# A change to a kernel

A Trainium2 kernel in raw Bass. Each change is traced through the code before it is run; then its result is given, and at the end why.

## The inputs

From the reference program:

~~~python
kernel_name = 'mk_rec_standalone_d1_rec_r8_b08e5a'
~~~

The reference program's inputs, by name, type and shape:

~~~text
r_dense_inputs: float32 [2048, 13]
r_sparse_inputs: int32 [2048, 26]
L0_rec_tables: float32 [26, 12500, 32]
L0_rec_w_z: float32 [26, 32, 256]
L0_rec_w_p: float32 [26, 26, 256]
L0_rec_l_b: float32 [256]
L0_rec_W1: float32 [269, 128]
L0_rec_b1: float32 [128]
L0_rec_Wf: float32 [128, 1]
L0_rec_bf: float32 [1]
~~~

## The kernel

This version passes the check below.

~~~python
from contextlib import ExitStack
import concourse.bass as bass
from concourse import mybir
F32 = mybir.dt.float32
I32 = mybir.dt.int32
U32 = mybir.dt.uint32
ALU = mybir.AluOpType
ACT = mybir.ActivationFunctionType
AX = mybir.AxisListType
P = 128
Q = 32
BANK = 512
DMA = 16
WHOLE = ([(0, 4), (4, 8), (8, 12), (12, 14), (14, 16)] + [(f, f + 1) for f in range(16, 26)],
         [(0, 4), (4, 8), (8, 10), (10, 12), (12, 13), (13, 14)] + [(f, f + 1) for f in range(14, 26)])
FINE = [(0, 4), (4, 6), (6, 8), (8, 10), (10, 12)] + [(f, f + 1) for f in range(12, 26)]
STEPS = [(g, 0, 4) + WHOLE for g in range(3)]
STEPS += [(3, 0, 4, FINE, FINE)]
PAIRS = 351
def pnn_kernel(nc, dense, sparse, tables, w_z, w_low, w_high, l_b, W1, b1, Wf, bf, out):
    BATCH, NF = sparse.shape
    ND = dense.shape[1]
    _, VOCAB, E = tables.shape
    NP, H = w_low.shape
    H1 = W1.shape[1]
    TILES = BATCH // P
    PER = P // E
    CH = (NF + PER - 1) // PER
    LAST = NF - PER * (CH - 1)
    HALVES = H // P
    QUADS = P // Q
    K = BANK // P
    ROUNDS = TILES // K
    FIRST_TILES = K
    LAST_STEP = len(STEPS) - 1
    UNITS_TO = [sum(len(step[3]) for step in STEPS[:i]) for i in range(len(STEPS) + 1)]
    STAGES_TO = [sum(len(step[4]) for step in STEPS[:i]) for i in range(len(STEPS) + 1)]
    MOVED = CH - 1
    BLOCKS = 3
    PLACES = 3
    BLOCK = PLACES * Q
    LATE = LAST * E
    EARLY = NP - (P - LATE)
    TAIL = BLOCKS
    PAIR_MOVES = [(0, 2), (2, 3), (TAIL, TAIL + 1)]
    NPM = len(PAIR_MOVES)
    COPIES = 3
    POOL_STAGE = len(STEPS[LAST_STEP][4]) - 2
    POOL_TILES = (STEPS[LAST_STEP][2] - STEPS[LAST_STEP][1]) // 2
    PART = BANK // 2
    PRODS = 4
    def pairs_before(g):
        return g * (g + 1) // 2
    def stage_pairs(i, s):
        first, end = STEPS[i][4][s]
        return pairs_before(end) - pairs_before(first)
    def chunk_fields(j):
        return LAST if j == CH - 1 else PER
    def chunk_rows(j):
        return E * chunk_fields(j)
    def unit_of(i, f):
        return next(u for u, (first, end) in enumerate(STEPS[i][3]) if first <= f < end)
    def pair_move_of(c):
        return next(m for m, (first, end) in enumerate(PAIR_MOVES) if first <= c < end)
    def block_rows(c):
        return min(EARLY - BLOCK * c, BLOCK) if c < TAIL else P
    def is_first(i):
        return i == 0 or STEPS[i - 1][0] < STEPS[i][0]
    def is_last(i):
        return i == LAST_STEP or STEPS[i + 1][0] > STEPS[i][0]
    def last_step(g):
        return next(i for i in range(len(STEPS)) if STEPS[i][0] == g and is_last(i))
    def stage_of(i, f):
        return next(s for s, (first, end) in enumerate(STEPS[i][4]) if first <= f < end)
    NPAIRS = pairs_before(NF)
    MOST = max((k1 - k0) * stage_pairs(i, s) for i, (g, k0, k1, units, stages) in enumerate(STEPS) for s in range(len(stages)))
    assert E == Q and PER == QUADS and BATCH % (P * K) == 0 and ND <= Q and H1 == P
    assert NPAIRS == NP == PAIRS and BLOCK * (BLOCKS - 1) < EARLY <= BLOCK * BLOCKS and LATE == 2 * Q
    assert all(units[-1][1] == stages[-1][1] == NF for g, k0, k1, units, stages in STEPS)
    table_rows = tables.rearrange("f v e -> (f v) e")
    with ExitStack() as ctx:
        def sb(name, shape, dt=F32):
            return ctx.enter_context(nc.sbuf_tensor(name, shape, dt))
        def ps(name, shape):
            return ctx.enter_context(nc.psum_tensor(name, shape, F32))
        def sem(name):
            return ctx.enter_context(nc.semaphore(name))
        raw = sb("raw", [P, TILES, NF], I32)
        wrap = sb("wrap", [P, TILES, NF])
        bounded = sb("bounded", [P, TILES, NF])
        field_start = sb("field_start", [P, NF], I32)
        which = sb("which", [P, TILES, NF], U32)
        ident = sb("ident", [P, P])
        dense_in = sb("dense_in", [P, TILES, Q])
        dense_T = sb("dense_T", [ND, ROUNDS, QUADS, K, Q])
        wz = sb("wz", [P, MOVED, H])
        w_pair = sb("w_pair", [P, TAIL + 1, H])
        w_back = sb("w_back", [P, TAIL + 1, H])
        w1 = sb("w1", [P, HALVES, H1])
        w1_dense = sb("w1_dense", [ND, H1])
        wf = sb("wf", [H1, 1])
        lb_col = sb("lb_col", [P, HALVES])
        b1_col = sb("b1_col", [H1, 1])
        bf_one = sb("bf_one", [1, 1])
        rows = sb("rows", [P, 2, K, NF, E])
        field_rows = sb("field_rows", [P, MOVED, QUADS, K, Q])
        prod = sb("prod", [P, PRODS, MOST * E])
        pairs = sb("pairs", [P, K, NP])
        pairs_T = sb("pairs_T", [P, TAIL + 1, K, PLACES, Q])
        pair_rows = sb("pair_rows", [P, TAIL + 1, QUADS, K, Q])
        hidden0 = sb("hidden0", [P, HALVES, BANK])
        hidden1 = sb("hidden1", [H1, BANK])
        scores = sb("scores", [1, BATCH])
        ps_copy = ps("ps_copy", [P, COPIES, BANK])
        ps_h0 = ps("ps_h0", [P, HALVES, BANK])
        ps_h1 = ps("ps_h1", [P, BANK])
        ps_end = ps("ps_end", [P, BANK])
        ps_turn = ps("ps_turn", [P, K, P])
        raw_in = sem("raw_in")
        rest_in = sem("rest_in")
        dense_loaded = sem("dense_loaded")
        wz_in = sem("wz_in")
        w_pair_in = sem("w_pair_in")
        mlp_in = sem("mlp_in")
        start_made = sem("start_made")
        ident_zero = sem("ident_zero")
        ident_made = sem("ident_made")
        wrap_made = sem("wrap_made")
        bounded_made = sem("bounded_made")
        which_made = sem("which_made")
        dense_zeroed = sem("dense_zeroed")
        w_pair_made = sem("w_pair_made")
        dense_turned = sem("dense_turned")
        dense_made = sem("dense_made")
        landed = [[sem(f"landed_{i}_{u}") for u in range(len(step[3]))] for i, step in enumerate(STEPS)]
        copied = sem("copied")
        multiplied = sem("multiplied")
        summed = sem("summed")
        pool_multiplied = sem("pool_multiplied")
        pool_added = sem("pool_added")
        pool_summed = sem("pool_summed")
        rows_turned = sem("rows_turned")
        rows_laid = sem("rows_laid")
        pairs_turned = sem("pairs_turned")
        pairs_laid = sem("pairs_laid")
        tail_turned = sem("tail_turned")
        lz_summed = sem("lz_summed")
        lp_summed = sem("lp_summed")
        hidden0_made = sem("hidden0_made")
        half_summed = sem("half_summed")
        half_made = sem("half_made")
        part_made = sem("part_made")
        h1_summed = sem("h1_summed")
        hidden1_made = sem("hidden1_made")
        logit_made = sem("logit_made")
        scored = sem("scored")
        stored = sem("stored")
        MLP_LOADS = 6
        PAIR_END = [BLOCK * PAIR_MOVES[0][1], BLOCK * PAIR_MOVES[1][1], NP]
        FIELD_END = [next(g for g in range(NF) if pairs_before(g + 1) >= end) for end in PAIR_END]
        def copies(i, u):
            g, k0, k1, units, stages = STEPS[i]
            first, end = units[u]
            return ps_copy[:, (UNITS_TO[i] + u) % COPIES, 0:(end - first) * (k1 - k0) * E]\
                .rearrange("p (f k e) -> p f k e", k=k1 - k0, e=E)
        def products(i, s):
            g, k0, k1, units, stages = STEPS[i]
            return prod[:, (STAGES_TO[i] + s) % PRODS, 0:(k1 - k0) * stage_pairs(i, s) * E]\
                .rearrange("p (k n e) -> p k n e", k=k1 - k0, e=E)
        def has_landed(engine, i, u):
            g, k0, k1, units, stages = STEPS[i]
            engine.wait_ge(landed[i][u], DMA * (k1 - k0) * (units[u][1] - units[u][0]))
        block = ctx.enter_context(nc.Block())
        @block.sync
        def _(sp):
            indices = sparse.rearrange("(p t) f -> p t f", t=TILES)
            sp.dma_start(raw[:, 0:FIRST_TILES, :], indices[:, 0:FIRST_TILES, :]).then_inc(raw_in, DMA)
            sp.dma_start(raw[:, FIRST_TILES:, :], indices[:, FIRST_TILES:, :]).then_inc(rest_in, DMA)
            sp.wait_ge(dense_zeroed, 1)
            sp.dma_start(dense_in[:, :, 0:ND], dense.rearrange("(p t) d -> p t d", t=TILES)).then_inc(dense_loaded, DMA)
            wz_rows = w_z.rearrange("f e h -> (f e) h")
            sp.dma_start(wz[:, :, :], wz_rows[0:MOVED * P, :].rearrange("(j p) h -> p j h", p=P)).then_inc(wz_in, DMA)
            sp.dma_start(w_pair[0:LATE, TAIL, :], wz_rows[MOVED * P:, :]).then_inc(wz_in, DMA)
            for w, w_dram in ((w_pair, w_low), (w_back, w_high)):
                sp.dma_start(w[0:BLOCK, 0:BLOCKS, :], w_dram[0:BLOCK * BLOCKS, :].rearrange("(c p) h -> p c h", p=BLOCK))\
                    .then_inc(w_pair_in, DMA)
                sp.dma_start(w[LATE:P, TAIL, :], w_dram[EARLY:NP, :]).then_inc(w_pair_in, DMA)
            sp.dma_start(w1[:, :, :], W1[0:H, :].rearrange("(c p) n -> p c n", p=P)).then_inc(mlp_in, DMA)
            sp.dma_start(w1_dense[:, :], W1[H:H + ND, :]).then_inc(mlp_in, DMA)
            sp.dma_start(wf[:, :], Wf[:, :]).then_inc(mlp_in, DMA)
            with nc.allow_non_contiguous_dma(reason="bias columns, a few hundred values"):
                sp.dma_start(lb_col[:, :], l_b.rearrange("(c p) -> p c", p=P)).then_inc(mlp_in, DMA)
                sp.dma_start(b1_col[:, :], b1.rearrange("(p o) -> p o", o=1)).then_inc(mlp_in, DMA)
            sp.dma_start(bf_one[:, :], bf.rearrange("(p o) -> p o", o=1)).then_inc(mlp_in, DMA)
            sp.wait_ge(scored, ROUNDS + 1)
            sp.dma_start(out.rearrange("b o -> o b"), scores[:, :]).then_inc(stored, DMA)
            sp.wait_ge(stored, DMA)
        @block.gpsimd
        def _(pool):
            nc.gpsimd.iota(field_start[:, :], pattern=[[VOCAB, NF]], base=0, channel_multiplier=0)\
                .then_inc(start_made, 1)
            nc.gpsimd.memset(ident[:, :], 0.0).then_inc(ident_zero, 1)
            pool.wait_ge(ident_zero, 1)
            nc.gpsimd.affine_select(out=ident[:, :], in_=ident[:, :], compare_op=ALU.not_equal, fill=1.0, base=0,
                                    pattern=[[-1, P]], channel_multiplier=1).then_inc(ident_made, 1)
            for i, (g, k0, k1, units, stages) in enumerate(STEPS):
                if i == 0:
                    pool.wait_ge(which_made, 1)
                if i == 1:
                    pool.wait_ge(which_made, 2)
                if g >= 2 and is_first(i):
                    pool.wait_ge(multiplied, STAGES_TO[last_step(g - 2) + 1])
                    pool.wait_ge(rows_turned, CH * (last_step(g - 2) + 1))
                for f in range(NF):
                    for k in range(k0, k1):
                        t = K * g + k
                        nc.gpsimd.indirect_dma_start(
                            rows[:, g % 2, k, f, :], None, table_rows,
                            bass.IndirectOffsetOnAxis(ap=which[:, t, f:f + 1], axis=0),
                        ).then_inc(landed[i][unit_of(i, f)], DMA)
            i = LAST_STEP
            group, k0, k1, units, stages = STEPS[i]
            for s in range(POOL_STAGE, len(stages)):
                low = 0 if s < len(stages) - 1 else k1 - k0 - POOL_TILES
                first, end = stages[s]
                has_landed(pool, i, unit_of(i, end - 1))
                pool.wait_ge(summed, STAGES_TO[i] + s - PRODS + 1)
                for g in range(first, end):
                    at = pairs_before(g) - pairs_before(first)
                    own = rows[:, group % 2, k0 + low:k1, g, :].rearrange("p k (o e) -> p k o e", o=1)
                    ins = nc.gpsimd.tensor_tensor(products(i, s)[:, low:, at:at + g + 1, :],
                                                  own.broadcast_to([P, k1 - k0 - low, g + 1, E]),
                                                  rows[:, group % 2, k0 + low:k1, 0:g + 1, :], ALU.mult)
                ins.then_inc(pool_multiplied, 1)
            low = k1 - k0 - POOL_TILES
            part = products(i, len(stages) - 1)[:, low:, :, :]
            for added, wide in enumerate((E // 2, E // 4, E // 8, E // 16)):
                if added:
                    pool.wait_ge(pool_added, added)
                else:
                    pool.wait_ge(pool_multiplied, len(stages) - POOL_STAGE)
                nc.gpsimd.tensor_tensor(part[:, :, :, 0:wide], part[:, :, :, 0:wide], part[:, :, :, wide:2 * wide],
                                        ALU.add).then_inc(pool_added, 1)
            pool.wait_ge(pool_added, 4)
            nc.gpsimd.tensor_tensor(pairs[:, k0 + low:k1, pairs_before(NF - 1):].rearrange("p k (n o) -> p k n o", o=1),
                                    part[:, :, :, 0:1], part[:, :, :, 1:2], ALU.add).then_inc(pool_summed, 1)
        @block.vector
        def _(dve):
            def indices(n, first, end):
                part = (slice(None), slice(first, end), slice(None))
                nc.vector.tensor_scalar(wrap[part], raw[part], 0.0, float(VOCAB), ALU.is_lt, ALU.mult)\
                    .then_inc(wrap_made, 1)
                dve.wait_ge(wrap_made, n)
                nc.vector.scalar_tensor_tensor(out=bounded[part], in0=raw[part], scalar=float(VOCAB - 1),
                                               in1=wrap[part], op0=ALU.min, op1=ALU.add).then_inc(bounded_made, 1)
                dve.wait_ge(bounded_made, n)
                starts = field_start[:, :].rearrange("p (o f) -> p o f", o=1).broadcast_to([P, end - first, NF])
                nc.vector.scalar_tensor_tensor(out=which[part], in0=bounded[part], scalar=0.0, in1=starts,
                                               op0=ALU.max, op1=ALU.add).then_inc(which_made, 1)
            def multiply(i, s):
                group, k0, k1, units, stages = STEPS[i]
                n = STAGES_TO[i] + s
                first, end = stages[s]
                shared = i == LAST_STEP and s == len(stages) - 1
                dve.wait_ge(copied, UNITS_TO[i] + unit_of(i, end - 1) + 1 - (len(stages) - 1 - POOL_STAGE if shared else 0))
                if n >= PRODS:
                    dve.wait_ge(summed, n - PRODS + 1)
                k1 -= POOL_TILES if shared else 0
                for g in range(first, end):
                    u = unit_of(i, g)
                    own = copies(i, u)[:, g - units[u][0], 0:k1 - k0, :].rearrange("p k (o e) -> p k o e", o=1)
                    at = pairs_before(g) - pairs_before(first)
                    ins = nc.vector.tensor_tensor(products(i, s)[:, 0:k1 - k0, at:at + g + 1, :],
                                                  own.broadcast_to([P, k1 - k0, g + 1, E]),
                                                  rows[:, group % 2, k0:k1, 0:g + 1, :], ALU.mult)
                ins.then_inc(multiplied, 1)
            def add_up(i, s):
                group, k0, k1, units, stages = STEPS[i]
                n = STAGES_TO[i] + s
                first, end = (pairs_before(g) for g in stages[s])
                tiles = k1 - k0
                if i == LAST_STEP and s == len(stages) - 1:
                    dve.wait_ge(multiplied, STAGES_TO[i] + POOL_STAGE + 1)
                    tiles -= POOL_TILES
                elif i == LAST_STEP and s >= POOL_STAGE:
                    dve.wait_ge(pool_multiplied, s - POOL_STAGE + 1)
                else:
                    dve.wait_ge(multiplied, n + 1)
                if group and is_first(i) and s == 0:
                    dve.wait_ge(pairs_turned, NPM * i)
                    dve.wait_ge(tail_turned, i)
                nc.vector.tensor_reduce(pairs[:, k0:k0 + tiles, first:end], products(i, s)[:, 0:tiles, :, :], AX.X, ALU.add)\
                    .then_inc(summed, 1)
            def turn_pairs(i, m):
                group, k0, k1, units, stages = STEPS[i]
                first, end = PAIR_MOVES[m]
                dve.wait_ge(summed, STAGES_TO[i] + stage_of(i, FIELD_END[m]) + 1)
                if i == LAST_STEP and m == NPM - 1:
                    dve.wait_ge(pool_summed, 1)
                if group and is_first(i):
                    dve.wait_ge(pairs_laid, NPM * (group - 1) + m + 1)
                if first < TAIL:
                    nc.vector.transpose(pairs_T[:, first:end, k0:k1, :, :].rearrange("p c k u b -> p k c (u b)"),
                                        pairs[:, k0:k1, BLOCK * first:BLOCK * end].rearrange("p k (c x) -> p k c x", x=BLOCK))\
                        .then_inc(pairs_turned, 1)
                else:
                    nc.vector.transpose(pairs_T[:, TAIL, k0:k1, 0:LAST, :].rearrange("p k u b -> p k (u b)"),
                                        pairs[:, k0:k1, EARLY:NP]).then_inc(pairs_turned, 1)
            def lay_tail(i):
                group, k0, k1, units, stages = STEPS[i]
                if group and is_first(i):
                    dve.wait_ge(lp_summed, (TAIL + 1) * group)
                for u in range(LAST):
                    for q in range(QUADS // 2):
                        ins = nc.vector.transpose(pair_rows[LATE + Q * u:LATE + Q * (u + 1), TAIL, q, k0:k1, :],
                                                  pairs[Q * q:Q * (q + 1), k0:k1, EARLY + Q * u:EARLY + Q * (u + 1)])
                ins.then_inc(tail_turned, 1)
            def make_hidden0_half(r):
                dve.wait_ge(half_summed, HALVES)
                nc.vector.tensor_scalar(hidden0[:, 1, :], ps_h0[:, 1, :], lb_col[:, 1:2], 0.0, ALU.add, ALU.max)\
                    .then_inc(half_made, 1)
            def make_hidden1_part():
                dve.wait_ge(h1_summed, ROUNDS + 1)
                dve.wait_ge(logit_made, ROUNDS - 1)
                nc.vector.tensor_scalar(hidden1[:, PART:], ps_end[:, 0:PART], b1_col[:, 0:1], 0.0, ALU.add, ALU.max)\
                    .then_inc(part_made, 1)
            dve.wait_ge(raw_in, DMA)
            dve.wait_ge(start_made, 1)
            indices(1, 0, FIRST_TILES)
            nc.vector.memset(dense_in[:, :, :], 0.0).then_inc(dense_zeroed, 1)
            dve.wait_ge(rest_in, DMA)
            indices(2, FIRST_TILES, TILES)
            dve.wait_ge(dense_turned, 1)
            for u in range(K):
                ins = nc.vector.tensor_scalar(dense_T[:, :, :, u, :],
                                              ps_end[Q * u:Q * u + ND, :].rearrange("d (r q b) -> d r q b", q=QUADS, b=Q),
                                              0.0, None, ALU.max)
            ins.then_inc(dense_made, 1)
            dve.wait_ge(w_pair_in, 4 * DMA)
            nc.vector.tensor_tensor(w_pair[0:BLOCK, 0:BLOCKS, :], w_pair[0:BLOCK, 0:BLOCKS, :],
                                    w_back[0:BLOCK, 0:BLOCKS, :], ALU.add)
            nc.vector.tensor_tensor(w_pair[LATE:P, TAIL, :], w_pair[LATE:P, TAIL, :], w_back[LATE:P, TAIL, :], ALU.add)\
                .then_inc(w_pair_made, 1)
            for i, (g, k0, k1, units, stages) in enumerate(STEPS):
                for s in range(len(stages) + 1):
                    if s < len(stages) and (i < LAST_STEP or s < POOL_STAGE or s == len(stages) - 1):
                        multiply(i, s)
                    if s:
                        add_up(i, s - 1)
                        for m in range(NPM):
                            if stage_of(i, FIELD_END[m]) == s - 1:
                                turn_pairs(i, m)
                lay_tail(i)
            make_hidden0_half(ROUNDS - 1)
            make_hidden1_part()
        @block.scalar
        def _(act):
            def copy_fields(i, u):
                g, k0, k1, units, stages = STEPS[i]
                first, end = units[u]
                n = UNITS_TO[i] + u - COPIES
                if n >= 0:
                    before = next(b for b in range(len(STEPS)) if n < UNITS_TO[b + 1])
                    last = STEPS[before][3][n - UNITS_TO[before]][1] - 1
                    act.wait_ge(multiplied, STAGES_TO[before] + stage_of(before, last) + 1)
                has_landed(act, i, u)
                nc.scalar.copy(copies(i, u), rows[:, g % 2, k0:k1, first:end, :].rearrange("p k f e -> p f k e")).then_inc(copied, 1)
            def lay_rows(i, j):
                g, k0, k1, units, stages = STEPS[i]
                n = chunk_rows(j)
                act.wait_ge(rows_turned, CH * i + j + 1)
                if g and is_first(i):
                    if j < MOVED:
                        act.wait_ge(lz_summed, MOVED * (g - 1) + j + 1)
                    else:
                        act.wait_ge(lp_summed, (TAIL + 1) * g)
                places = field_rows[0:n, j, :, k0:k1, :] if j < MOVED else pair_rows[0:n, TAIL, :, k0:k1, :]
                nc.scalar.copy(places, ps_turn[0:n, k0:k1, :].rearrange("p k (q b) -> p q k b", b=Q)).then_inc(rows_laid, 1)
            def lay_pairs(r, m, u):
                first, end = PAIR_MOVES[m]
                if u == 0:
                    act.wait_ge(pairs_turned, NPM * last_step(r) + m + 1)
                    if r:
                        act.wait_ge(lp_summed, (TAIL + 1) * (r - 1) + end)
                for q in range(QUADS):
                    ins = nc.scalar.copy(pair_rows[Q * u:Q * (u + 1), first:end, q, :, :],
                                         pairs_T[Q * q:Q * (q + 1), first:end, :, u, :])
                if u == PLACES - 1:
                    ins.then_inc(pairs_laid, 1)
            def lay_last_pairs(i):
                g, k0, k1, units, stages = STEPS[i]
                act.wait_ge(pairs_turned, NPM * (i + 1))
                if g and is_first(i):
                    act.wait_ge(lp_summed, (TAIL + 1) * g)
                for u in range(LAST):
                    for q in range(QUADS // 2, QUADS):
                        ins = nc.scalar.copy(pair_rows[LATE + Q * u:LATE + Q * (u + 1), TAIL, q, k0:k1, :],
                                             pairs_T[Q * q:Q * (q + 1), TAIL, k0:k1, u, :])
                ins.then_inc(pairs_laid, 1)
            def make_hidden0(r):
                if r == 0:
                    act.wait_ge(mlp_in, DMA * MLP_LOADS)
                else:
                    act.wait_ge(h1_summed, r)
                if r < ROUNDS - 1:
                    act.wait_ge(lp_summed, (TAIL + 1) * (r + 1))
                else:
                    act.wait_ge(half_summed, 1)
                for h in range(HALVES if r < ROUNDS - 1 else 1):
                    nc.scalar.activation(hidden0[:, h, :], ps_h0[:, h, :], ACT.Relu, bias=lb_col[:, h:h + 1])\
                        .then_inc(hidden0_made, 1)
            def make_hidden1(r):
                act.wait_ge(h1_summed, r + 1)
                if r:
                    act.wait_ge(logit_made, r)
                columns = slice(0, PART if r == ROUNDS - 1 else BANK)
                nc.scalar.activation(hidden1[:, columns], ps_h1[:, columns], ACT.Relu, bias=b1_col[:, 0:1])\
                    .then_inc(hidden1_made, 1)
            def make_scores(r):
                act.wait_ge(logit_made, r + 1)
                places = scores[:, :].rearrange("o (q b t) -> o q t b", q=QUADS, t=TILES)[:, :, K * r:K * (r + 1), :]
                nc.scalar.activation(places, ps_end[0:1, :].rearrange("o (q t b) -> o q t b", q=QUADS, b=Q), ACT.Sigmoid,
                                     bias=bf_one[:, 0:1]).then_inc(scored, 1)
            def make_scores_part(p):
                act.wait_ge(logit_made, ROUNDS + p)
                half = QUADS // 2
                places = scores[:, :].rearrange("o (q b t) -> o q t b", q=QUADS, t=TILES)\
                    [:, half * p:half * (p + 1), K * (ROUNDS - 1):, :]
                nc.scalar.activation(places, ps_copy[0:1, p, 0:PART].rearrange("o (q t b) -> o q t b", q=half, b=Q), ACT.Sigmoid,
                                     bias=bf_one[:, 0:1]).then_inc(scored, 1)
            for i, (g, k0, k1, units, stages) in enumerate(STEPS):
                laid = 0
                for u, (first, end) in enumerate(units):
                    if i < LAST_STEP or first < stages[POOL_STAGE][0] or end == NF:
                        copy_fields(i, u)
                    if i and u == 0:
                        lay_last_pairs(i - 1)
                    if g and is_first(i):
                        if u == 0:
                            make_hidden0(g - 1)
                        if u == 1:
                            make_hidden1(g - 1)
                        if u == 2:
                            make_scores(g - 1)
                    while PER * laid + chunk_fields(laid) <= first:
                        lay_rows(i, laid)
                        laid += 1
                    if is_last(i) and 22 <= first < 25:
                        lay_pairs(g, 0, first - 22)
                for j in range(laid, CH):
                    lay_rows(i, j)
                if is_last(i):
                    for u in range(PLACES):
                        lay_pairs(g, 1, u)
            lay_last_pairs(LAST_STEP)
            make_hidden0(ROUNDS - 1)
            make_hidden1(ROUNDS - 1)
            for p in range(HALVES):
                make_scores_part(p)
        @block.tensor
        def _(pe):
            pe.wait_ge(ident_made, 1)
            pe.wait_ge(dense_loaded, DMA)
            for g in range(TILES // QUADS):
                ins = nc.tensor.transpose(ps_end[:, g * P:(g + 1) * P],
                                          dense_in[:, QUADS * g:QUADS * (g + 1), :].rearrange("p t d -> p (t d)"),
                                          ident[:, :])
            ins.then_inc(dense_turned, 1)
            pe.wait_ge(dense_made, 1)
            def turn_rows(i, j):
                g, k0, k1, units, stages = STEPS[i]
                n = chunk_fields(j)
                for u in range(unit_of(i, PER * j), unit_of(i, PER * j + n - 1) + 1):
                    has_landed(pe, i, u)
                if i or j:
                    pe.wait_ge(rows_laid, CH * i + j)
                for k in range(k0, k1):
                    ins = nc.tensor.transpose(ps_turn[0:E * n, k, :],
                                              rows[:, g % 2, k, PER * j:PER * j + n, :].rearrange("p f e -> p (f e)"),
                                              ident[:, :])
                ins.then_inc(rows_turned, 1)
            def sum_lz(r, j):
                if r == 0 and j == 0:
                    pe.wait_ge(wz_in, DMA * 2)
                if r and j == 0:
                    pe.wait_ge(hidden0_made, HALVES * r)
                pe.wait_ge(rows_laid, CH * last_step(r) + j + 1)
                for h in range(HALVES):
                    ins = nc.tensor.matmul(ps_h0[:, h, :], wz[:, j, h * P:(h + 1) * P],
                                           field_rows[:, j, :, :, :].rearrange("p q t b -> p (q t b)"),
                                           start=(j == 0), stop=False)
                ins.then_inc(lz_summed, 1)
            def sum_lp(r, c):
                if r == 0 and c == 0:
                    pe.wait_ge(w_pair_made, 1)
                pe.wait_ge(pairs_laid, NPM * r + pair_move_of(c) + 1)
                if c == TAIL:
                    pe.wait_ge(rows_laid, CH * (last_step(r) + 1))
                    pe.wait_ge(tail_turned, last_step(r) + 1)
                n = block_rows(c)
                for h in range(HALVES):
                    ins = nc.tensor.matmul(ps_h0[:, h, :], w_pair[0:n, c, h * P:(h + 1) * P],
                                           pair_rows[0:n, c, :, :, :].rearrange("p q t b -> p (q t b)"),
                                           start=False, stop=(c == TAIL))
                    if r == ROUNDS - 1 and c == TAIL:
                        ins.then_inc(half_summed, 1)
                if r < ROUNDS - 1 or c < TAIL:
                    ins.then_inc(lp_summed, 1)
            def sum_dense(r):
                if r == 0:
                    pe.wait_ge(mlp_in, DMA * MLP_LOADS)
                else:
                    pe.wait_ge(hidden1_made, r)
                columns = dense_T[:, r, :, :, :].rearrange("d q t b -> d (q t b)")
                if r < ROUNDS - 1:
                    nc.tensor.matmul(ps_h1[:, :], w1_dense[:, :], columns, start=True, stop=False)
                else:
                    pe.wait_ge(scored, r)
                    nc.tensor.matmul(ps_h1[:, 0:PART], w1_dense[:, :], columns[:, 0:PART], start=True, stop=False)
                    nc.tensor.matmul(ps_end[:, 0:PART], w1_dense[:, :], columns[:, PART:], start=True, stop=False)
            def sum_h1(r):
                for h in range(HALVES):
                    pe.wait_ge(hidden0_made, HALVES * r + h + 1)
                    ins = nc.tensor.matmul(ps_h1[:, :], w1[:, h, :], hidden0[:, h, :], start=False, stop=(h == HALVES - 1))
                ins.then_inc(h1_summed, 1)
            def sum_h1_parts():
                for h in range(HALVES):
                    if h:
                        pe.wait_ge(half_made, 1)
                    else:
                        pe.wait_ge(hidden0_made, HALVES * (ROUNDS - 1) + 1)
                    for p in range(HALVES):
                        bank = ps_end if p else ps_h1
                        ins = nc.tensor.matmul(bank[:, 0:PART], w1[:, h, :], hidden0[:, h, PART * p:PART * (p + 1)],
                                               start=False, stop=(h == HALVES - 1))
                        if h == HALVES - 1:
                            ins.then_inc(h1_summed, 1)
            def sum_logit_part(p):
                if p:
                    pe.wait_ge(part_made, 1)
                else:
                    pe.wait_ge(hidden1_made, ROUNDS)
                    pe.wait_ge(multiplied, STAGES_TO[LAST_STEP + 1] - 1)
                nc.tensor.matmul(ps_copy[0:1, p, 0:PART], wf[:, :], hidden1[:, PART * p:PART * (p + 1)], start=True, stop=True)\
                    .then_inc(logit_made, 1)
            def sum_logit(r):
                pe.wait_ge(hidden1_made, r + 1)
                if r:
                    pe.wait_ge(scored, r)
                nc.tensor.matmul(ps_end[0:1, :], wf[:, :], hidden1[:, :], start=True, stop=True).then_inc(logit_made, 1)
            for i, (r, k0, k1, units, stages) in enumerate(STEPS):
                if not is_last(i):
                    for j in range(CH):
                        turn_rows(i, j)
                    continue
                for j in range(MOVED):
                    turn_rows(i, j)
                    if j:
                        sum_lz(r, j - 1)
                    if j == 2:
                        sum_dense(r)
                for c in range(*PAIR_MOVES[0]):
                    sum_lp(r, c)
                turn_rows(i, MOVED)
                sum_lz(r, MOVED - 1)
                for c in range(*PAIR_MOVES[1]):
                    sum_lp(r, c)
                sum_lp(r, TAIL)
                if r < ROUNDS - 1:
                    sum_h1(r)
                    sum_logit(r)
            sum_h1_parts()
            for p in range(HALVES):
                sum_logit_part(p)
_INS = ['r_dense_inputs', 'r_sparse_inputs', 'L0_rec_tables', 'L0_rec_w_z', 'w_low', 'w_high', 'L0_rec_l_b',
        'L0_rec_W1', 'L0_rec_b1', 'L0_rec_Wf', 'L0_rec_bf']
def kernel(**inputs):
    import numpy as _np
    import concourse.bacc as _bacc
    from concourse import mybir as _mybir
    from concourse.bass_utils import run_bass_kernel_spmd as _run
    w_p = _np.asarray(inputs['L0_rec_w_p'])
    places = [(f, g) for g in range(w_p.shape[0]) for f in range(g + 1)]
    w_low = _np.zeros((PAIRS, w_p.shape[2]), w_p.dtype)
    w_high = _np.zeros_like(w_low)
    for i, (f, g) in enumerate(places):
        w_low[i] = w_p[f, g]
        if f < g:
            w_high[i] = w_p[g, f]
    laid = dict(inputs, w_low=w_low, w_high=w_high)
    nc = _bacc.Bacc("TRN2", target_bir_lowering=False, num_devices=1)
    arrays, args = {}, []
    for name in _INS:
        a = _np.ascontiguousarray(laid[name])
        arrays[f"in_{name}"] = a
        args.append(nc.dram_tensor(f"in_{name}", a.shape, _mybir.dt.from_np(a.dtype), kind="ExternalInput").ap())
    batch = inputs['r_dense_inputs'].shape[0]
    args.append(nc.dram_tensor("out_0", (batch, 1), _mybir.dt.float32, kind="ExternalOutput").ap())
    pnn_kernel(nc, *args)
    r = _run(nc, [arrays], core_ids=[0])
    return r.results[0]["out_0"]
~~~

## The check

Each version is built for the chip and then run in the instruction-level simulator with its race detector on. The run must end, and the outputs must be finite and agree with the reference within bounds. A version can fail by a data race, a semaphore race, a deadlock, NaN or inf, wrong values, a read of memory that it has not written, or a refusal by the build. The simulator fills memory that was never written with NaN and refuses most reads of bytes that still belong to an earlier tile. The race detector takes semaphore waits and drains, with what follows from them, as order. Queue order serves between TensorE's matmuls and transposes, except in the row-tile case below; on another engine it does not order a compute instruction's write after an earlier compute instruction's read, whatever the distance. It also counts as data races, when nothing orders them, two engines on one PSUM bank and 32-partition quadrant, reads included; two matmuls from different row tiles of one tiling mode into one bank and quadrant; and two Pool instructions in which different Q7 cores both read or both write the same 16 partitions, the cores being counted from each operand's start partition. A wait on an engine's compute instruction covers its earlier compute instructions. Most reads of SBUF or PSUM bytes last written under another tensor's name are refused, padding included.

## Change 1, to the kernel above

~~~diff
--- before.py
+++ after.py
@@ -15,7 +15,8 @@
          [(0, 4), (4, 8), (8, 10), (10, 12), (12, 13), (13, 14)] + [(f, f + 1) for f in range(14, 26)])
 FINE = [(0, 4), (4, 6), (6, 8), (8, 10), (10, 12)] + [(f, f + 1) for f in range(12, 26)]
 STEPS = [(g, 0, 4) + WHOLE for g in range(3)]
-STEPS += [(3, 0, 4, FINE, FINE)]
+LEAD = [(0, 4), (4, 8)] + [(f, f + 2) for f in range(8, 26, 2)]
+STEPS += [(3, 2, 4, LEAD, LEAD), (3, 0, 2, FINE, FINE)]
 PAIRS = 351
 def pnn_kernel(nc, dense, sparse, tables, w_z, w_low, w_high, l_b, W1, b1, Wf, bf, out):
     BATCH, NF = sparse.shape
@@ -45,7 +46,7 @@
     PAIR_MOVES = [(0, 2), (2, 3), (TAIL, TAIL + 1)]
     NPM = len(PAIR_MOVES)
     COPIES = 3
-    POOL_STAGE = len(STEPS[LAST_STEP][4]) - 2
+    POOL_STAGE = len(STEPS[LAST_STEP][4]) - 3
     POOL_TILES = (STEPS[LAST_STEP][2] - STEPS[LAST_STEP][1]) // 2
     PART = BANK // 2
     PRODS = 4
@@ -144,6 +145,7 @@
         pairs_turned = sem("pairs_turned")
         pairs_laid = sem("pairs_laid")
         tail_turned = sem("tail_turned")
+        early_tail_laid = sem("early_tail_laid")
         lz_summed = sem("lz_summed")
         lp_summed = sem("lp_summed")
         hidden0_made = sem("hidden0_made")
@@ -396,7 +398,7 @@
                     for q in range(QUADS // 2, QUADS):
                         ins = nc.scalar.copy(pair_rows[LATE + Q * u:LATE + Q * (u + 1), TAIL, q, k0:k1, :],
                                              pairs_T[Q * q:Q * (q + 1), TAIL, k0:k1, u, :])
-                ins.then_inc(pairs_laid, 1)
+                ins.then_inc(pairs_laid if is_last(i) else early_tail_laid, 1)
             def make_hidden0(r):
                 if r == 0:
                     act.wait_ge(mlp_in, DMA * MLP_LOADS)
@@ -497,6 +499,8 @@
                 if c == TAIL:
                     pe.wait_ge(rows_laid, CH * (last_step(r) + 1))
                     pe.wait_ge(tail_turned, last_step(r) + 1)
+                    if r == ROUNDS - 1:
+                        pe.wait_ge(early_tail_laid, 1)
                 n = block_rows(c)
                 for h in range(HALVES):
                     ins = nc.tensor.matmul(ps_h0[:, h, :], w_pair[0:n, c, h * P:(h + 1) * P],
~~~

### Trace

1. Hunks.
 - STEPS: round 3 splits into step 3 `(3, 2, 4, LEAD, LEAD)` and step 4 `(3, 0, 2, FINE, FINE)`. This touches `rows`, `prod`, `pairs`, `pairs_T`, `ps_copy`, `ps_turn`, the `landed` list and all per-step counts.
 - `POOL_STAGE` goes from len-2 to len-3: stage ownership in step 4, `multiplied`, `pool_multiplied`, `copied`.
 - New semaphore `early_tail_laid`.
 - `lay_last_pairs` increments it for a step that is not last.
 - `sum_lp` waits for it at the tail of round 3.

2. Sizes. LEAD has 2+9 = 11 units and FINE has 5+14 = 19. A copy takes at most 4*2*32 = 256 floats of a 512 bank in the new steps. `MOST` is 104 (4 tiles * 26 pairs); LEAD's largest is 2*51 = 102. `landed` grows to 45+11+19 = 75; with 39 named semaphores that is 114, under the 256 on the core, of which some are reserved. All legal.

3. Counts across the split. `STAGES_TO` = 0, 18, 36, 54, 65, 84; `UNITS_TO` = 0, 15, 30, 45, 56, 75. CH = 7.
 - `pairs_turned` rises 3 per step. `lay_pairs(3, 0, 0)` waits for 3*4+1 = 13, which follows both steps' block 0 transposes.
 - `pairs_laid`: would step 3 spoil `NPM * r`? `lay_last_pairs(3)` goes to `early_tail_laid`, so round 3 adds three and reaches 12, as `sum_lp(3, TAIL)` needs.
 - `rows_laid` 35 and `tail_turned` 5 are both reached.

4. Reuse in step 4, where the `is_first` waits are skipped. `turn_pairs(3, m)` already waited for `pairs_laid` 7, 8, 9. `lay_tail(3)` and `lay_last_pairs(3)` waited for `lp_summed` 12, and `lay_rows(3, j)` for its `lz_summed`. Those waits sit earlier on the same engines and cover tiles 0:2 too. `ps_turn` stays serialized: `turn_rows(4, 0)` waits for `rows_laid` 28.

5. Does step 3 block itself? ScalarE runs copy (3,0), `lay_last_pairs(2)`, `make_hidden0(2)`, then `make_hidden1(2)` at u=1 and `make_scores(2)` at u=2. PE finishes `sum_logit(2)` before `turn_rows(3, 0)`, which `lay_rows(3, 0)` at u=1 needs after `make_hidden1(2)`. `sum_dense(3)` finds `scored` at 3. No cycle here.

6. Step 4 with `POOL_STAGE` = 16. Pool multiplies stages 16 (field 23), 17 (field 24) and one tile of 18. For s=16 it waits for `summed` 65+13, so stage 12, the previous user of that `prod` slot, has been read; s=18 waits for stage 14.
 VectorE multiplies when `s < POOL_STAGE or s == len(stages) - 1`, hence stages 0..15 and 18: 17 increments. Last `add_up` waits for 65+16+1 = 82, and 65+17 = 82 is reached.
 ScalarE copies units 0..15 and 18, also 17. `multiply(4, 18)` waits for 56+18+1-2 = 73 = 56+17, reached. Pool's final sum waits for `pool_multiplied` 3, reached.

7. Which other wait counts `multiplied` at the end? `sum_logit_part(0)` has `pe.wait_ge(multiplied, STAGES_TO[LAST_STEP + 1] - 1)`, i.e. 84-1 = 83. Before the change only stage 17 was skipped on VectorE: 54+19 = 73 stages, 72 increments, and the wait was for 72. Now stages 16 and 17 are both skipped, so `multiplied` ends at 65+17 = 82. The only increment is `ins.then_inc(multiplied, 1)` in `multiply`; Pool increments `pool_multiplied`. The value 83 is never reached.

8. Following it on: PE stops in front of the logit matmul, `logit_made` stays at 3, `make_scores_part(0)` waits for 4, `scored` stays at 3, and SP waits in `sp.wait_ge(scored, ROUNDS + 1)` for 5. `make_hidden1_part` itself needs only `h1_summed` 5 and `logit_made` 3, so VectorE finishes, but the run cannot end.

9. Remaining: Pool reads `rows[..., 0:g + 1, :]` after waiting only for its own unit's landing, with the older fields partly covered by `summed`. For stage 16 the fields left to that are 21 and 22; the earlier stage 17 left 22 and 23. The printed waits do not show a separate closure for these landings, though as many fields are left to this as before.
 The `early_tail_laid` wait is met: `lay_last_pairs(3)` runs in step 4 at u=0 after `pairs_turned` 12.

10. Weighing. The stuck wait for 83 against a final 82 holds on every schedule; the landing question is only possible. The forecast is a hang in PE at `sum_logit_part(0)`, with ScalarE and SP waiting behind it.

Verdict before the run: it deadlocks (chance of passing: 2 in 100).

### Result

The version deadlocked.

~~~text
DeadlockException: Deadlock detected!
simulate(): machine quiescent with 15 timeline(s) still parked — deadlock:
  Core 0: PE is stuck at I-2791 (Matmult, kernel.py:548): multiplied (Sem192) is 82 and must be >= 83. Everything found on this core that adds to it has run; DVE I-1889 (TensorTensor, kernel.py:275) is the last in program order.
  Core 0: PL is stuck at I-2808 (EventSemaphore, just after kernel.py:247): barrier_Pool_Activation_PE_DVE_SP_gather (Sem96) is 1 and must be >= 4. ACT I-2799 (Drain, just after kernel.py:431) would add 1, but comes 3 instructions after I-2386, where ACT is stuck; 2 more instructions would add to it.
  Core 0: DVE is stuck at I-2804 (EventSemaphore, just after kernel.py:327): barrier_Pool_Activation_PE_DVE_SP_release (Sem97) is 0 and must be >= 1. PL I-2809 (EventSemaphore) would add 4, but comes 1 instruction after I-2808, where PL is stuck.
  Core 0: ACT is stuck at I-2386 (Activation, kernel.py:431): logit_made (Sem211) is 3 and must be >= 4. PE I-2791 (Matmult, kernel.py:548) would add 1, but PE is stuck at it; 1 more instruction would add to it.
  Core 0: SP is stuck at I-69 (DMAC
~~~

## Trying a fix

Step 7 found it: at I-2791 `sum_logit_part(0)` asks for `multiplied` 84-1 = 83, but VectorE now skips stages 16 and 17 and ends at 65+17 = 82. The repair needs the `POOL_STAGE` count that `add_up` already uses for the last stage.

~~~diff
--- before.py
+++ after.py
@@ -545,5 +545,5 @@
                 else:
                     pe.wait_ge(hidden1_made, ROUNDS)
-                    pe.wait_ge(multiplied, STAGES_TO[LAST_STEP + 1] - 1)
+                    pe.wait_ge(multiplied, STAGES_TO[LAST_STEP] + POOL_STAGE + 1)
                 nc.tensor.matmul(ps_copy[0:1, p, 0:PART], wf[:, :], hidden1[:, PART * p:PART * (p + 1)], start=True, stop=True)\
                     .then_inc(logit_made, 1)
~~~

The wait becomes 65+16+1 = 82, the final count, so it is reachable and still follows every VectorE read of `ps_copy` before PE writes banks 0 and 1. The pairs, rows and tail counts recount correctly. The remaining risk is the landing of fields 21 and 22 that Pool reads at stage 16; the passing version left two fields to the same cover, so this weighs little. Chance of passing: 90 in 100.

The patched version passed the check.

The run confirms that 82 is reachable and that nothing else stops the split round in the check; the patched version was not run on a chip. The patch cures the fault: the logit matmul still waits for VectorE's last multiply. It gives up no part of the change, and the code shows no other wait left with the old number of skipped stages. The landing of fields 21 and 22 is left as it was.

## Why change 1 failed

A wait for at least a count can ask for no more than the increments that the code makes. The `- 1` in `sum_logit_part` encoded one stage left to Pool, which held in the passing kernel: 54 + 18 = 72 = 73 - 1. That wait kept PE off `ps_copy` until VectorE's last read. A chip would hang too (not run): the wait is unsatisfiable, a cause that the Trainium skill's page on debugging hangs lists.

The trace in hindsight. The forecast was right. Step 7 decided it, after step 6 had counted 17 VectorE multiplies, and the stop of ScalarE in step 8 matches the message. One slip in step 6: "Pool's final sum waits for `pool_multiplied` 3"; that wait precedes the first of Pool's four additions into `part`, and the final sum waits for `pool_added` 4. Step 4 has a smaller one: `lay_rows(3, j)` waits for `lz_summed` only up to j = 6 - 1 = 5, and `lay_rows(3, 6)`, which writes `pair_rows`, waits for `lp_summed` 12; the reuse is covered all the same. The deadlock rests on neither. Step 9's doubt, Pool's stage 16 reading fields 21 and 22 after waiting only for its own unit, has its like in the passing kernel, with fields 22 and 23 at stage 17. The check reported no race there in the patched version, which is no proof for the chip. The conclusions of steps 3 to 5 are borne out: the patch leaves the split round's code as it is, and the patched version passed.

To carry over. When a change moves stages from one engine to another, recount every wait on the semaphore of the engine that lost them, including waits on other engines outside the diff whose constant, such as `- 1`, encodes the old number of skipped stages.
